# Transformer block: layer norm, QK-normed rotary causal attention, quantised feed-forward

A Trainium2 kernel in raw Bass, and a series of changes to it. Each change is traced through the code, then its result is given.

The kernel runs four batches, each in four steps, one per group of heads, and overlaps the work of neighbouring steps and batches. The tensor engine projects, transposes, scores and attends into PSUM tensors of 2 KiB per partition. The scalar and vector engines evacuate them, often as a high part and a remainder, and the GpSimd engine does the rotary products and the last two of the eight steps that quantise the activations. Each engine has its own hand-written stream, with the first and last batch peeled off around a `Fori` loop. Nothing but counting semaphores orders one stream against another, so every wait value must match the increments that its producers make.

## The inputs

The reference program's inputs, by name, type and shape:

~~~text
L0_attn_x: float32 [4, 512, 512]
L0_attn_w_qkv: float32 [512, 1536]
L0_attn_w_out: float32 [512, 512]
L0_attn_q_gamma: float32 [32]
L0_attn_k_gamma: float32 [32]
L0_ffn_weight: float32 [512, 512]
~~~

## The kernel

This version passes the check below. Parts that the changes do not touch are left out, as marked.

~~~python
from contextlib import ExitStack
import numpy as np
import concourse.bass as bass
from concourse import mybir
ALU = mybir.AluOpType
ACT = mybir.ActivationFunctionType
AX = mybir.AxisListType
F32 = mybir.dt.float32
F32R = mybir.dt.float32r
BF16 = mybir.dt.bfloat16
I32 = mybir.dt.int32
P = 128
B, N, D = 4, 512, 512
HD = 32
HALF = HD // 2
HG = P // HD
G = D // P
TT = N // P
QKV_G = 3 * P
SPLIT_ROWS = 3 * HD
SHIFT_ROW = SPLIT_ROWS
LN_EPS = 1e-5
RMS_EPS = 1e-6
THETA = 10000.0
NEG = -1e30
# ... lines 26 to 28 left out
EXPONENT_BITS = 0x7F800000
SM_SCALE = 1.0 / float(np.sqrt(HD))
S_UNITS = ([(0, (0, 1, 2, 3))] + [(1, (0, 1)), (1, (2, 3))]
           + [(2, (j,)) for j in range(HG)] + [(3, (j,)) for j in range(HG)])
NS = len(S_UNITS)
ST_UNITS = ([[(j, 0, 0)] for j in range(HG)]
            + [[(j, 1, 0), (j, 3, N - P)] for j in range(HG)]
            + [[(j, 2, 0), (j + 1, 2, N // 2)] for j in (0, 2)])
NST = len(ST_UNITS)
STACKS = 6
QC = 8
QC_V = 6
OUT_AT = {(0, 3): 0, (0, 4): 1, (1, 0): 2, (1, 1): 3}
H_AT = ((), (), (0, 1), (2, 3), ())
Q8_AT = (0, 3)
FFN_AT = (1, 4)
SCORES_AT = (0, 1, 2, 4, 5, 6, 7, 9, 10, 11, 12)
MAX_AT = 14
def ffn_bank(t, g):
    return (t % 2 + 1 + g) % 4
# ... lines 49 to 55 left out
def build_program(nc, x, w_qkv, w_out, q_gamma, k_gamma, w_ffn, rope, out):
    with ExitStack() as ctx:
        def sb(name, shape, dt=F32):
            return ctx.enter_context(nc.sbuf_tensor(name, shape, dt))
        def ps(name, shape, dt=F32):
            return ctx.enter_context(nc.psum_tensor(name, shape, dt))
        def sem(name):
            return ctx.enter_context(nc.semaphore(name))
# ... lines 64 to 99 left out
        bounce = nc.dram_tensor("bounce", (2, 2, 2, P, N), F32, kind="Internal").ap()
# ... lines 101 to 121 left out
        sp_ = [ps(f"sp{i}", [P, 512]) for i in range(2)]
        tp = [ps(f"tp{i}", [P, 512]) for i in range(2)]
        pv = ps("pv", [P, 512])
        dn = ps("dn", [P, 512])
        slot = gp + sp_
        s_wload = [sem(f"w_loaded{i}") for i in range(G)]
        s_tload = sem("tables_loaded")
        s_const = sem("constants_ready")
        s_ident = sem("identity_ready")
        s_pool_c = sem("constants_step")
        s_const_v = sem("vector_constants_ready")
        s_fold = sem("tables_folded")
        s_whi = sem("wqkv_hi_ready")
# ... lines 135 to 198 left out
        wffn_stage = [x1[:, 3, :], prob[:, 9, :], att[:], v[:, 3].rearrange("p t n -> p (t n)")]
        def of_groups(w, lo, hi):
            return w.rearrange("p (c n) -> p c n", c=3)[:, :, lo * P:hi * P]
        W_PARTS = ((0, 1), (1, 2), (2, G))
        def f(ap):
            return ap.bitcast(F32)
        def quant_bufs(t, tail=False):
            if tail and t >= 2:
                return prob[:, 2 * t, :], prob[:, 2 * t + 1, :]
            return (xh[:, 2, :], xh[:, 3, :]) if t % 2 else (y[:], mag[:])
        def summed(n):
            return n + 1
        def batches(eng, body):
            body(0, True, False)
            with eng.Fori(1, B - 1) as b:
                body(b, False, False)
            body(B - 1, False, True)
        block = ctx.enter_context(nc.Block())
        @block.sync
        def _(q):
            x_t = x.rearrange("b (t p) d -> b p t d", p=P)
            out_t = out.rearrange("b (t p) d -> b t p d", p=P)
            def stack(s, hg):
                for i, (src, ready) in enumerate(((qkT_hi, s_qk_hi), (qkT_lo, s_qk_lo))):
                    q.wait_ge(ready, 2 * (s + 1))
                    q.dma_start(bounce[hg % 2, i].rearrange("c p n -> p c n"), f(src[:])).then_inc(s_bounce[i], 16)
                for r, i in ((0, 0), (1, 0), (2, 0), (2, 1), (1, 1), (0, 1)):
                    part = int((r, i) in ((2, 0), (1, 1)))
                    q.wait_ge(s_bounce[part], 16 * (s + 1))
                    q.dma_start(f((q_stack, k_stack)[i][r * HD:(r + 1) * HD, hg % 2, :, :]),
                                bounce[hg % 2, part, i].rearrange("(j p) n -> p j n", p=HD)).then_inc(s_stack, 16)
            def store(p, tiles):
                for t in tiles:
                    q.wait_ge(s_acc, summed(G * (4 * p + t + 1)))
                    q.dma_start(out_t[bass.ds(p, 1), t].rearrange("o p d -> p (o d)"),
                                x1[:, t, :]).then_inc(s_out, 16)
            q.dma_start(xh[:], x_t[0]).then_inc(s_x, 16)
            for i in range(G):
                q.dma_start(wq_stage[i], w_qkv[i * P:(i + 1) * P, :]).then_inc(s_wload[i], 16)
            q.dma_start(table, rope).then_inc(s_tload, 16)
            q.dma_start(gamma[:, 0, :], q_gamma.rearrange("(o n) -> o n", o=1).to_broadcast([P, HD])).then_inc(s_tload, 16)
            q.dma_start(gamma[:, 1, :], k_gamma.rearrange("(o n) -> o n", o=1).to_broadcast([P, HD])).then_inc(s_tload, 16)
            for t in range(TT):
                q.dma_start(wffn_stage[t], w_ffn[t * P:(t + 1) * P, :]).then_inc(s_wffn_ld, 16)
            stack(0, 0)
            def body(b, first, last):
                for hg in range(G):
                    s = 4 * b + hg
                    if not (last and hg == 3):
                        stack(s + 1, (hg + 1) % G)
                    if first and hg == 0:
                        q.wait_ge(s_wq_T, G)
                        q.dma_start(x1[:], w_out.rearrange("(g p) n -> p g n", p=P)).then_inc(s_wout_ld, 16)
                    if first and hg == 3:
                        q.wait_ge(s_wout_lo, 1)
                    if hg == 3:
                        if not first:
                            store(b - 1, range(TT))
                            q.wait_ge(s_out, 16 * TT * b)
                        q.dma_start(x1[:], x_t[bass.ds(b, 1)].rearrange("o p t d -> p (o t) d")).then_inc(s_x1l, 16)
            batches(q, body)
            store(B - 1, range(TT))
            q.wait_ge(s_out, 16 * B * TT)
        @block.tensor
        def _(pe):
# ... lines 264 to 269 left out
            def banks_free(s):
                pe.wait_ge(s_mneg, s + 1)
                pe.wait_ge(s_raw, min(TT * (s + 3), TT * G * B) if isinstance(s, int) else TT * (s + 3))
            def step_start(b, hg, first, last):
                s = 4 * b + hg
                if hg == 1 and first:
                    pe.wait_ge(s_wffn_lo, G)
                if first and hg == 0:
                    pe.wait_ge(s_wffn_lo, G - 1)
                    pe.wait_ge(s_wlo, G * len(W_PARTS))
                    return
                banks_free(s - 1)
                if hg == 0:
                    pe.wait_ge(s_acc, summed(G * TT * (b - 1)))
                if hg == 1 and not first:
# ... lines 285 to 291 left out
            def transpose_h(b, t):
                pe.wait_ge(s_h, TT * b + t + 1)
                if isinstance(b, int) and b == 0:
                    pass
                elif isinstance(b, int) and b == 1:
                    if t == 0:
                        banks_free(1)
                else:
                    pe.wait_ge(s_x1, TT * (b - 2) + t + 1)
                for g in range(G):
                    mm = pe.transpose(slot[t][:, g * P:(g + 1) * P], xh[:, t, g * P:(g + 1) * P], ident[:])
                mm.then_inc(s_hT, 1)
            def project(s, hg, t, blocks=range(G)):
                if blocks[0] == 0 and t >= 2:
                    pe.wait_ge(s_raw, TT * s + t - 1)
                a_hi, a_lo = hT_hi[:, t], hT_lo[:, t]
                dst = gp[t % 2][:, 0:QKV_G]
                w_hi, w_lo = (w.rearrange("p g (c n) -> p g c n", c=3)[:, :, :, hg * P:(hg + 1) * P]
                              for w in (wqkv_hi[:], wqkv_lo[:]))
                for i in blocks:
                    pe.matmul(dst, a_hi[:, i, :], w_hi[:, i], start=(i == 0), stop=False)
                    pe.matmul(dst, a_hi[:, i, :], w_lo[:, i], start=False, stop=False)
                    mm = pe.matmul(dst, a_lo[:, i, :], w_hi[:, i], start=False, stop=(i == G - 1))
                if blocks[-1] == G - 1:
                    mm.then_inc(s_qkv, 1)
            def transpose_qk(s):
                pe.wait_ge(s_rope, s + 1)
                if not (isinstance(s, int) and s < 2):
                    pe.wait_ge(s_exp, NST * (s - 1))
                for i in range(2):
                    for t in range(TT):
                        mm = pe.transpose(tp[i][:, t * P:(t + 1) * P], rot[:, t, i * P:(i + 1) * P], ident[:])
                    mm.then_inc(s_qkT, 1)
            def scores(s, hg, u):
                t, heads = S_UNITS[u]
                if u == 0:
                    pe.wait_ge(s_stack, 16 * STACKS * (s + 1))
                if not (isinstance(s, int) and s == 0 and u < 2):
                    pe.wait_ge(s_max, NS * s + u - 1)
                bank = sp_[(NS * hg + u) % 2]
                q_st, k_st = q_stack[0:SPLIT_ROWS, hg % 2], k_stack[0:SPLIT_ROWS, hg % 2]
                width = (t + 1) * P
                for i in range(len(heads)):
                    pe.matmul(bank[:, i * width + t * P:(i + 1) * width], ident_bf[:], mask_q[:], start=(i == 0), stop=False,
                              skip_group_check=True)
                for i, j in enumerate(heads):
                    lo = i * width
                    mm = pe.matmul(bank[:, lo:lo + width], q_st[:, j, t * P:(t + 1) * P],
                                   k_st[:, j, 0:width], start=False, stop=True,
                                   skip_group_check=True)
                mm.then_inc(s_S, 1)
            def transpose_max(s, hg):
                pe.wait_ge(s_max, NS * (s + 1))
                pe.transpose(sp_[0][0:HG * TT, 0:P], rowmax[:, hg % 2, :], ident[:]).then_inc(s_mT, 1)
            def t_scores(s, hg, v, more1):
                if v == 0:
                    pe.wait_ge(s_m, 16 * (s + 1))
                if v < 2 and more1:
                    pe.wait_ge(s_qk_lo, 2 * (s + 1) + v + 1)
                else:
                    pe.wait_ge(s_exp, NST * s + v - 1)
                bank = tp[v % 2]
                q_st, k_st = q_stack[0:SHIFT_ROW + 1, hg % 2], k_stack[0:SHIFT_ROW + 1, hg % 2]
                for i, (j, kt, lo) in enumerate(ST_UNITS[v]):
                    pe.matmul(bank[:, lo:lo + P], ident_bf[:], mask_k[:], start=(i == 0), stop=False,
                              skip_group_check=True)
                for j, kt, lo in ST_UNITS[v]:
                    width = N - kt * P
                    mm = pe.matmul(bank[:, lo:lo + width], k_st[:, j, kt * P:(kt + 1) * P],
                                   q_st[:, j, kt * P:N], start=False, stop=True,
                                   skip_group_check=True)
                mm.then_inc(s_T, 1)
            def attend(s, hg, units, need, first_chunk, last_chunk, sums=(False, True)):
                pe.wait_ge(s_exp, NST * s + need)
                if first_chunk and not (isinstance(s, int) and s == 0):
# ... lines 367 to 380 left out
                if True in sums:
                    mm.then_inc(s_pv, 1)
            def out_proj(p, t, s):
                if t == 0:
                    pe.wait_ge(s_att_lo, G * (p + 1))
                if t in (0, 2):
                    banks_free(s)
                cols = slice(t * P, (t + 1) * P)
                split_product(slot[t][:], lambda i: attT_hi[:, i, cols], lambda i: attT_lo[:, i, cols],
                              lambda i: wout_hi[:, i, :], lambda i: wout_lo[:, i, :], G).then_inc(s_op, 1)
            def transpose_q8(p, t, s):
                n = TT * p + t
                pe.wait_ge(s_q[t], QC * (p + 1))
                if t == 0 or (t == 2 and s is not None):
                    banks_free(s)
                elif t == 2:
                    pe.wait_ge(s_acc, summed(G * (n - 1) + 3))
                else:
                    pe.wait_ge(s_acc, summed(G * (n - 1) + 1))
                for g in range(G):
                    mm = pe.transpose(slot[t % 2][:].bitcast(BF16)[:, g * P:(g + 1) * P],
                                      q8[:, t % 2, g * P:(g + 1) * P], ident_bf[:])
                mm.then_inc(s_qT, 1)
            def ffn(p, t):
                n = TT * p + t
                pe.wait_ge(s_qTc, n + 1)
                for g in range(G):
# ... lines 408 to 412 left out
                    pe.matmul(bank[:], q8T[:, g, :], wffn_hi[:, g, :], start=True, stop=False)
                    pe.matmul(bank[:], q8T[:, g, :], wffn_lo[:, g, :], start=False, stop=True).then_inc(s_ff, 1)
            def transpose_wffn(t):
                pe.wait_ge(s_wq, (QC + 1) * (t + 1))
                if t < 2:
                    pe.wait_ge(s_raw, TT * 2)
                for g in range(G):
                    mm = pe.transpose(slot[t][:, g * P:(g + 1) * P], wffn_stage[t][:, g * P:(g + 1) * P], ident[:])
                mm.then_inc(s_wq_T, 1)
            def slot_work(b, hg, k, first, last):
                s = 4 * b + hg
                if not first and (hg, k) in OUT_AT:
                    out_proj(b - 1, OUT_AT[hg, k], s)
                if hg == 1 and not last:
                    for t in H_AT[k]:
                        transpose_h(b + 1, t)
                if first and hg == 0 and k == 3:
                    banks_free(s)
                    transpose_wffn(TT - 1)
                if hg >= 2 and not first and k in Q8_AT:
                    transpose_q8(b - 1, 2 * (hg - 2) + Q8_AT.index(k), s)
                if hg >= 2 and not first and k in FFN_AT:
                    ffn(b - 1, 2 * (hg - 2) + FFN_AT.index(k))
            def body(b, first, last):
                for hg in range(G):
                    s = 4 * b + hg
                    more1 = not (last and hg == 3)
                    more2 = not (last and hg >= 2)
                    step_start(b, hg, first, last)
                    for c in range(G * TT):
                        if more2:
                            project(s + 2, (hg + 2) % G, c // G, [c % G])
                        if c == G and more1:
                            transpose_qk(s + 1)
                        if c in SCORES_AT:
                            scores(s, hg, SCORES_AT.index(c))
                        if c == MAX_AT:
                            transpose_max(s, hg)
                    if not (first and hg == 0):
                        attend(s - 1, (hg - 1) % G, range(4, 8), 8, False, False)
                        attend(s - 1, (hg - 1) % G, range(8, 10), 10, False, True)
                    for k in range(5):
                        slot_work(b, hg, k, first, last)
                        t_scores(s, hg, 2 * k, more1)
                        t_scores(s, hg, 2 * k + 1, more1)
                        if k == 2:
                            attend(s, hg, range(0, 4), 4, True, False, (False,))
                    attend(s, hg, range(0, 4), 4, False, False, (True,))
# ... lines 461 to 466 left out
                project(0, 0, t)
            pe.wait_ge(s_raw, TT)
            pe.wait_ge(s_wlo, 2 * G)
            for t in range(TT):
                project(1, 1, t)
            transpose_qk(0)
            for t in range(TT - 1):
                transpose_wffn(t)
            pe.wait_ge(s_const_v, 1)
            pe.wait_ge(s_const, 1)
            batches(pe, body)
            last = G * B - 1
            attend(last, 3, range(4, 8), 8, False, False)
# ... lines 480 to 498 left out
        def _(act):
            x_t = x.rearrange("b (t p) d -> b p t d", p=P)
            def h_hi(b, t):
                act.wait_ge(s_hT, TT * b + t + 1)
                if t == 0 and not (isinstance(b, int) and b == 0):
                    act.wait_ge(s_qkv, TT * G * b)
                act.copy(hT_hi[:, t, :, :].rearrange("p g n -> p (g n)"), slot[t][:]).then_inc(s_hT_hi, 1)
            def copy_qkv(s, hg, t):
                act.wait_ge(s_qkv, TT * s + t + 1)
                if t == 0 and not (isinstance(s, int) and s == 0):
                    act.wait_ge(s_rsum, s)
                if t == 0 and not (isinstance(s, int) and s < 4):
                    act.wait_ge(s_pv, 3 * (s - 3))
                act.copy(qk[:, t, :], gp[t % 2][:, 0:2 * P]).then_inc(s_qk, 1)
                act.copy(v[:, hg, t, :], gp[t % 2][:, 2 * P:3 * P]).then_inc(s_raw, 1)
            def square(s):
                act.wait_ge(s_qk, TT * (s + 1))
                if isinstance(s, int) and s == 0:
                    act.wait_ge(s_fold, 6)
                act.activation(tmp[:], qk[:], ACT.Square).then_inc(s_sq, 1)
            def qk_hi(s):
                for i in range(2):
                    act.wait_ge(s_qkT, 2 * s + i + 1)
                    if i == 0 and not (isinstance(s, int) and s == 0):
                        act.wait_ge(s_bounce[0], 16 * s)
                    act.copy(qkT_hi[:, i, :], tp[i][:]).then_inc(s_qk_hi, 1)
# ... lines 525 to 527 left out
                    act.wait_ge(s_pv, 3 * (s - 1) + v // 4 + 1)
                act.activation(prob[:, v, :], tp[v % 2][:], ACT.Exp, scale=SM_SCALE).then_inc(s_exp, 1)
            def att_hi(s, hg):
                act.wait_ge(s_att, s + 1)
                act.copy(attT_hi[:, hg, :], att[:]).then_inc(s_att_hi, 1)
            def ln_apply(b):
                act.wait_ge(s_nm, b + 1)
                for t in range(TT):
                    act.activation(xh[:, t, :], xh[:, t, :], ACT.Identity, bias=ln_nm[:, t:t + 1],
                                   scale=ln_rs[:, t:t + 1]).then_inc(s_h, 1)
            def ffn_ln_apply(p, t, tail=False):
                act.wait_ge(s_fnm, p + 1)
                dst, _ = quant_bufs(t, tail)
                if tail and t == 2:
                    act.wait_ge(s_pv, 3 * G * B)
                act.activation(dst, x1[:, t, :], ACT.Identity, bias=f_nm[:, t:t + 1],
                               scale=f_rs[:, t:t + 1]).then_inc(s_h2, 1)
            def wffn_split_hi(t):
                act.wait_ge(s_wq_T, t + 1)
                act.copy(wffn_hi[:, :, t * P:(t + 1) * P],
                         slot[t][:].rearrange("p (g n) -> p g n", g=G)).then_inc(s_wffn_hi, 1)
            def q8_copy(p, t):
                n = TT * p + t
                act.wait_ge(s_qT, 2 + n + 1)
                act.copy(q8T[:].rearrange("p g n -> p (g n)"), slot[t % 2][:].bitcast(BF16)[:, 0:D]).then_inc(s_qTc, 1)
            def slot_work(b, hg, k, first, last):
                if hg == 1 and not last:
                    for t in H_AT[k]:
                        h_hi(b + 1, t)
                if first and hg == 0 and k == 3:
                    wffn_split_hi(TT - 1)
                if hg >= 2 and not first and k in Q8_AT:
                    q8_copy(b - 1, 2 * (hg - 2) + Q8_AT.index(k))
            def body(b, first, last):
                for hg in range(G):
                    s = 4 * b + hg
                    more2 = not (last and hg >= 2)
                    if hg == 0 and not last:
                        act.wait_ge(s_hT, TT * (b + 1))
                        act.dma_start(xh[:], x_t[bass.ds(b + 1, 1)].rearrange("o p t d -> p (o t) d")).then_inc(s_x, 16)
                    if hg >= 2 and not first:
                        ffn_ln_apply(b - 1, 2 * (hg - 2))
                    if more2:
                        copy_qkv(s + 2, (hg + 2) % G, 0)
                    if not (last and hg == 3):
                        qk_hi(s + 1)
                    if hg >= 2 and not first:
                        ffn_ln_apply(b - 1, 2 * (hg - 2) + 1)
                    if more2:
                        for t in range(1, TT - 1):
                            copy_qkv(s + 2, (hg + 2) % G, t)
                    act.wait_ge(s_mT, s + 1)
                    if not (first and hg == 0):
                        act.wait_ge(s_m, 16 * s)
                    act.mul(negmax[:], sp_[0][0:HG * TT, 0:P], -1.0).then_inc(s_mneg, 1)
                    act.wait_ge(s_mneg, s + 1)
                    act.dma_start(f(q_stack[SHIFT_ROW:SHIFT_ROW + 1, hg % 2, :, :]), f(negmax[:])).then_inc(s_m, 16)
                    if more2:
                        copy_qkv(s + 2, (hg + 2) % G, TT - 1)
                        square(s + 2)
                    for k in range(5):
                        slot_work(b, hg, k, first, last)
                        exp(s, 2 * k)
                        exp(s, 2 * k + 1)
                        if k == 1 and hg == 0 and not first:
                            att_hi(s - 1, (hg - 1) % G)
                    if hg == 0 and not last:
                        ln_apply(b + 1)
                    if first and hg == 1:
                        act.wait_ge(s_wout_ld, 16)
                        act.copy(wout_hi[:], x1[:]).then_inc(s_wout_hi, 1)
                    if hg > 0:
                        if hg == 1 and not first:
                            act.wait_ge(s_op, TT * b)
                        att_hi(s - 1, (hg - 1) % G)
            def split_hi(lo, hi, i):
                act.copy(of_groups(wqkv_hi[:, i, :], lo, hi), of_groups(wq_stage[i], lo, hi)).then_inc(s_whi, 1)
            ln_apply(0)
            for i in range(G):
                act.wait_ge(s_wload[i], 16)
                split_hi(*W_PARTS[0], i)
                h_hi(0, i)
            for part in (1, 2):
                for i in range(G):
                    split_hi(*W_PARTS[part], i)
            for t in range(TT):
                copy_qkv(0, 0, t)
            square(0)
            for t in range(TT):
                copy_qkv(1, 1, t)
            qk_hi(0)
            square(1)
            for t in range(TT - 1):
                wffn_split_hi(t)
            act.wait_ge(s_wlo, G * len(W_PARTS))
            batches(act, body)
            att_hi(G * B - 1, 3)
            for t in range(TT):
                ffn_ln_apply(B - 1, t, True)
# ... lines 627 to 629 left out
        def _(dve):
            def ln_stats(b):
                dve.wait_ge(s_x, 16 * (b + 1))
                for t in range(TT):
                    dve.bn_stats(ln_st[:, t, :], xh[:, t, :]).then_inc(s_st, 1)
                dve.wait_ge(s_st, TT * (b + 1))
                dve.tensor_copy(wait_v[:], ones[:, 0:1])
                for t in range(TT):
                    dve.bn_aggr(ln_mv[:, t, :], ln_st[:, t, :]).then_inc(s_mv, 1)
                dve.wait_ge(s_mv, TT * (b + 1))
                dve.tensor_scalar(ln_var[:], ln_mv[:, :, 1], LN_EPS, None, ALU.add).then_inc(s_var, 1)
            def ln_shift(b):
                dve.wait_ge(s_rs, b + 1)
                dve.scalar_tensor_tensor(out=ln_nm[:], in0=ln_mv[:, :, 0], scalar=-1.0, in1=ln_rs[:],
                                         op0=ALU.mult, op1=ALU.mult).then_inc(s_nm, 1)
            def h_lo(b, tiles):
                for t in tiles:
                    dve.wait_ge(s_hT_hi, TT * b + t + 1)
                    dve.tensor_tensor(hT_lo[:, t, :, :].rearrange("p g n -> p (g n)"), slot[t][:],
                                      f(hT_hi[:, t, :, :]).rearrange("p g n -> p (g n)"),
                                      ALU.subtract).then_inc(s_hT_lo, 1)
            def square_sums(s):
                dve.wait_ge(s_sq, s + 1)
                dve.tensor_reduce(ss[:], tmp[:].rearrange("p t (h n) -> p (t h) n", n=HD), AX.X, ALU.add).then_inc(s_ss, 1)
                dve.wait_ge(s_ss, s + 1)
                dve.tensor_scalar(ssv[:], ss[:], 1.0 / HD, RMS_EPS, ALU.mult, ALU.add).then_inc(s_ssv, 1)
            def rotated(s):
                dve.wait_ge(s_sin, 4 * (s + 1))
                dve.wait_ge(s_cos, 2 * (s + 1))
                dve.tensor_tensor(rot[:], rot[:], tmp[:], ALU.add).then_inc(s_rsum, 1)
            def qk_lo(s):
                for i in range(2):
                    dve.wait_ge(s_qk_hi, 2 * s + i + 1)
                    if i == 0 and not (isinstance(s, int) and s == 0):
                        dve.wait_ge(s_bounce[1], 16 * s)
                    dve.tensor_tensor(qkT_lo[:, i, :], tp[i][:], f(qkT_hi[:, i, :]), ALU.subtract).then_inc(s_qk_lo, 1)
            def row_max(s, hg, u):
                if u == 0 and not (isinstance(s, int) and s < 2):
# ... lines 668 to 672 left out
                src = sp_[(NS * hg + u) % 2][:, 0:w * len(heads)].rearrange("p (j n) -> p j n", n=w)
                dve.tensor_reduce(m[:, heads[0]:heads[-1] + 1, t], src, AX.X, ALU.max).then_inc(s_max, 1)
            def normalise(s, k):
                if k == 0:
                    dve.wait_ge(s_pv, 3 * (s + 1))
                    if not (isinstance(s, int) and s == 0):
                        dve.wait_ge(s_att_lo, s)
                    dve.transpose(att[:], dn[:]).then_inc(s_dt, 1)
                elif k == 1:
                    dve.wait_ge(s_dt, s + 1)
                    dve.reciprocal(den_r[:], att[:].rearrange("p (c n) -> p c n", n=HD)[:, :, 0]).then_inc(s_dr, 1)
                elif k == 2:
                    dve.wait_ge(s_dr, s + 1)
                    dve.transpose(att[:], den_r[:].unsqueeze(2).to_broadcast([P, N // HD, HD])).then_inc(s_db, 1)
                else:
                    dve.wait_ge(s_db, s + 1)
                    dve.tensor_tensor(att[:], pv[:], att[:], ALU.mult).then_inc(s_att, 1)
            def quantise(k, src, scale, done, at, y=y[:], mag=mag[:]):
                blk = src.rearrange("p (g n) -> p g n", g=G)
                if k > 0:
                    dve.wait_ge(done, at + k)
                if k == 0:
                    i = dve.tensor_reduce(amax[:], blk, AX.X, ALU.max, apply_absolute_value=True)
# ... lines 696 to 704 left out
                else:
                    i = dve.tensor_scalar(mag, mag, FP8_MIN_NORMAL, ROUND_4BIT, ALU.max, ALU.mult)
                i.then_inc(done, 1)
            def ffn_moments(p):
                dve.wait_ge(s_fst, 9 * p + TT)
# ... lines 710 to 714 left out
            def ffn_shift(p):
                dve.wait_ge(s_frs, p + 1)
                dve.scalar_tensor_tensor(out=f_nm[:], in0=f_mv[:, :, 0], scalar=-1.0, in1=f_rs[:],
                                         op0=ALU.mult, op1=ALU.mult).then_inc(s_fnm, 1)
            def ffn_quant(p, t, k, tail=False):
                if k == 0:
                    dve.wait_ge(s_h2, TT * p + t + 1)
                val, step = quant_bufs(t, tail)
                quantise(k, val, scl[:, t, :], s_q[t], QC * p, val, step)
            def ffn_sum(p, t):
                n = TT * p + t
                for g in range(G):
# ... lines 727 to 730 left out
                    dve.scalar_tensor_tensor(out=a, in0=slot[ffn_bank(t, g)][:], scalar=scl[:, t, g:g + 1],
                                             in1=a, op0=ALU.mult, op1=ALU.add).then_inc(s_acc, 1)
            def out_sum(p, t):
                if t == 0:
# ... lines 735 to 737 left out
            def ffn_stats(p, t):
                dve.wait_ge(s_x1, TT * p + t + 1)
                dve.bn_stats(f_st[:, t, :], x1[:, t, :]).then_inc(s_fst, 1)
            def wffn_quant(t):
                if t == 0:
                    dve.wait_ge(s_wffn_ld, 16 * TT)
                at = (QC + 1) * t
                for k in range(QC_V):
                    quantise(k, wffn_stage[t], scl[:, 0, :], s_wq, at)
                dve.wait_ge(s_wq, at + QC_V)
                dve.tensor_tensor(y[:], y[:], mag[:], ALU.add).then_inc(s_wq, 1)
                dve.wait_ge(s_wq, at + QC_V + 1)
                dve.tensor_tensor(y[:], y[:], mag[:], ALU.subtract).then_inc(s_wq, 1)
                dve.wait_ge(s_wq, at + QC)
                dve.tensor_tensor(wffn_stage[t].rearrange("p (g n) -> p g n", g=G), y[:].rearrange("p (g n) -> p g n", g=G),
                                  scl[:, 0, :].unsqueeze(2).to_broadcast([P, G, P]), ALU.mult).then_inc(s_wq, 1)
                dve.wait_ge(s_wq, at + QC + 1)
            def wffn_split(t):
                dve.wait_ge(s_wffn_hi, t + 1)
                cols = slice(t * P, (t + 1) * P)
                dve.tensor_tensor(wffn_lo[:, :, cols], slot[t][:].rearrange("p (g n) -> p g n", g=G),
                                  f(wffn_hi[:, :, cols]), ALU.subtract).then_inc(s_wffn_lo, 1)
            def body(b, first, last):
                for hg in range(G):
                    s = 4 * b + hg
                    more2 = not (last and hg >= 2)
                    quant = [2 * (hg - 2), 2 * (hg - 2) + 1] if hg >= 2 and not first else []
                    for u in range(NS):
                        row_max(s, hg, u)
                        if u == 5 and not (last and hg == 3):
                            qk_lo(s + 1)
                        if hg == 2 and u == 0 and not first:
                            ffn_shift(b - 1)
                        if quant and 1 <= u <= QC_V:
                            ffn_quant(b - 1, quant[0], u - 1)
                        if quant and u > QC_V:
                            ffn_quant(b - 1, quant[1], u - QC_V - 1)
                    if hg == 0 and not last:
                        ln_stats(b + 1)
                    if quant:
                        for k in range(NS - 1 - QC_V, QC_V):
                            ffn_quant(b - 1, quant[1], k)
                    for k in range(4):
                        if k == 0 and more2:
                            square_sums(s + 2)
                        if not (first and hg == 0):
                            normalise(s - 1, k)
                    if first and hg == 0:
                        wffn_quant(TT - 1)
                        wffn_split(TT - 1)
                    if hg == 0 and not last:
                        ln_shift(b + 1)
                    if quant:
                        ffn_sum(b - 1, quant[0])
                    if more2:
                        rotated(s + 2)
                    if hg == 0 and not first:
                        for t in (0, 1):
                            out_sum(b - 1, t)
                            ffn_stats(b - 1, t)
                    if first and hg == 2:
                        dve.wait_ge(s_wout_hi, 1)
                        dve.tensor_tensor(wout_lo[:], x1[:], f(wout_hi[:]), ALU.subtract).then_inc(s_wout_lo, 1)
                    if hg == 1:
                        if not first:
                            for t in (2, 3):
                                out_sum(b - 1, t)
                                ffn_stats(b - 1, t)
                            ffn_moments(b - 1)
                        if not last:
                            h_lo(b + 1, range(TT))
                    if quant:
                        ffn_sum(b - 1, quant[1])
            dve.memset(ones[:], 1.0).then_inc(s_const_v, 1)
            dve.wait_ge(s_const_v, 1)
            dve.memset(wait_v[:], 0.0).then_inc(s_acc, 1)
            for i in range(2):
                dve.memset(q8[:, i, 0:2], 0.0).then_inc(s_qT, 1)
            ln_stats(0)
            ln_shift(0)
            h_lo(0, range(TT))
            def split_lo(part):
                lo, hi = W_PARTS[part]
                for i in range(G):
                    dve.wait_ge(s_whi, G * part + i + 1)
                    dve.tensor_tensor(of_groups(wqkv_lo[:, i, :], lo, hi), of_groups(wq_stage[i], lo, hi),
                                      f(of_groups(wqkv_hi[:, i, :], lo, hi)), ALU.subtract).then_inc(s_wlo, 1)
            split_lo(0)
            split_lo(1)
            dve.wait_ge(s_tload, 48)
            for i in range(2):
                dve.tensor_tensor(rope_c[:, i], table[:, 0], gamma[:, i, :].unsqueeze(1).to_broadcast([P, TT, HD]),
                                  ALU.mult).then_inc(s_fold, 1)
                for h in range(2):
                    dve.tensor_tensor(rope_s[:, i, :, h * HALF:(h + 1) * HALF], table[:, 1, :, h * HALF:(h + 1) * HALF],
                                      gamma[:, i, (1 - h) * HALF:(2 - h) * HALF].unsqueeze(1).to_broadcast([P, TT, HALF]),
                                      ALU.mult).then_inc(s_fold, 1)
            dve.wait_ge(s_fold, 6)
            split_lo(2)
            wffn_quant(0)
            square_sums(0)
            rotated(0)
            wffn_quant(1)
            qk_lo(0)
            square_sums(1)
            wffn_quant(2)
            rotated(1)
            for t in range(TT - 1):
                wffn_split(t)
            batches(dve, body)
            for k in range(4):
                normalise(G * B - 1, k)
            p = B - 1
            for t in range(TT):
                out_sum(p, t)
# ... lines 853 to 861 left out
        def _(pool):
            def power(dst, src, done):
                pool.tensor_tensor(dst, src, half_neg[:, 0:src.shape[-1]], ALU.pow).then_inc(done, 1)
            def cos_part(s):
                raw = qk[:].rearrange("p t (i j n) -> p t i j n", i=2, j=HG)
                r = rot[:].rearrange("p t (i j n) -> p t i j n", i=2, j=HG)
                pool.wait_ge(s_qk, TT * (s + 1))
                if not (isinstance(s, int) and s == 0):
                    pool.wait_ge(s_qkT, 2 * s)
                for i in range(2):
                    cos = rope_c[:, i, :, :].unsqueeze(2).to_broadcast([P, TT, HG, HD])
                    pool.tensor_tensor(r[:, :, i], raw[:, :, i], cos, ALU.mult).then_inc(s_cos, 1)
            def sin_part(s):
                raw = qk[:].rearrange("p t (i j n) -> p t i j n", i=2, j=HG)
                t4 = tmp[:].rearrange("p t (i j n) -> p t i j n", i=2, j=HG)
                pool.wait_ge(s_ss, s + 1)
                for i in range(2):
                    for h in range(2):
                        src = raw[:, :, i, :, (1 - h) * HALF:(2 - h) * HALF]
                        sin = rope_s[:, i, :, h * HALF:(h + 1) * HALF].unsqueeze(2).to_broadcast([P, TT, HG, HALF])
                        pool.tensor_tensor(t4[:, :, i, :, h * HALF:(h + 1) * HALF], src, sin, ALU.mult).then_inc(s_sin, 1)
            def head_norm(s):
                pool.wait_ge(s_ssv, s + 1)
                if not (isinstance(s, int) and s == 0):
                    pool.wait_ge(s_rope, s)
                power(rs[:], ssv[:], s_rrs)
                pool.wait_ge(s_rsum, s + 1)
                pool.wait_ge(s_rrs, s + 1)
                r = rot[:].rearrange("p t (h n) -> p (t h) n", n=HD)
                pool.tensor_tensor(r, r, rs[:].unsqueeze(2).to_broadcast([P, 2 * HG * TT, HD]), ALU.mult).then_inc(s_rope, 1)
            def round_fp8(p, t, tail=False):
                val, step = quant_bufs(t, tail)
                q, at = s_q[t], QC * p + QC_V
                pool.wait_ge(q, at)
                pool.tensor_tensor(val, val, step, ALU.add).then_inc(q, 1)
                pool.wait_ge(q, at + 1)
                pool.wait_ge(s_qT, TT * p + t + 1)
                pool.tensor_tensor(q8[:, t % 2, :], val, step, ALU.subtract).then_inc(q, 1)
            def att_lo(s, hg):
                pool.wait_ge(s_att_hi, s + 1)
                pool.tensor_tensor(attT_lo[:, hg, :], att[:], f(attT_hi[:, hg, :]), ALU.subtract).then_inc(s_att_lo, 1)
            def ln_power(b):
                pool.wait_ge(s_var, b + 1)
                power(ln_rs[:], ln_var[:], s_rs)
            def ffn_power(p):
                pool.wait_ge(s_fst, 9 * (p + 1))
                power(f_rs[:], f_var[:], s_frs)
            def body(b, first, last):
                for hg in range(G):
                    s = 4 * b + hg
                    if hg == 0 and not last:
                        ln_power(b + 1)
                    if hg == 2 and not first:
                        ffn_power(b - 1)
                    t = 2 * (hg - 2)
                    if hg >= 2 and not first:
                        round_fp8(b - 1, t)
                    if not (last and hg >= 2):
                        cos_part(s + 2)
                    if hg == 0 and not first:
                        att_lo(s - 1, (hg - 1) % G)
                    if not (last and hg >= 2):
                        sin_part(s + 2)
                    if hg >= 2 and not first:
                        round_fp8(b - 1, t + 1)
                    if not (last and hg >= 2):
                        head_norm(s + 2)
                    if hg > 0:
                        att_lo(s - 1, (hg - 1) % G)
            def step(ins, count=[0]):
                count[0] += 1
                ins.then_inc(s_pool_c, 1)
# ... lines 934 to 945 left out
            step(pool.memset(f(k_stack[SHIFT_ROW:SHIFT_ROW + HD, :, :, :]), 1.0))
            pool.affine_select(mask_k[:], mask_k[:], pattern=[[1, P]], compare_op=ALU.is_ge, fill=NEG,
                               base=0, channel_multiplier=-1).then_inc(s_const, 1)
            pool.wait_ge(s_fold, 6)
            for g in range(2):
                cos_part(g)
                sin_part(g)
                head_norm(g)
            batches(pool, body)
            att_lo(G * B - 1, 3)
            ffn_power(B - 1)
            for t in range(TT):
                round_fp8(B - 1, t, True)
_NAMES = ["L0_attn_x", "L0_attn_w_qkv", "L0_attn_w_out", "L0_attn_q_gamma", "L0_attn_k_gamma", "L0_ffn_weight"]
def kernel(**inputs):
# ... lines 961 to 967 left out
    args = [nc.dram_tensor(n, a.shape, _mybir.dt.from_np(a.dtype), kind="ExternalInput").ap() for n, a in arrays.items()]
    args.append(nc.dram_tensor("out_0", (B, N, D), _mybir.dt.float32, kind="ExternalOutput").ap())
# ... lines 970 to 973 left out
~~~

## The check

Each version is built for the chip and then run in the instruction-level simulator with its race detector on. The run must end, and the outputs must be finite and agree with the reference within bounds. A version can fail by a data race (a PSUM bank conflict among them), a semaphore race, a deadlock, NaN or inf, wrong values, a read of memory that it has not written, or a refusal by the build. The simulator fills memory that was never written with NaN and refuses most reads of bytes that still belong to an earlier tile.

## Change 1, to the kernel above

~~~diff
--- before.py
+++ after.py
@@ -331,9 +331,10 @@
                 bank = sp_[(NS * hg + u) % 2]
                 q_st, k_st = q_stack[0:SPLIT_ROWS, hg % 2], k_stack[0:SPLIT_ROWS, hg % 2]
                 width = (t + 1) * P
-                for i in range(len(heads)):
-                    pe.matmul(bank[:, i * width + t * P:(i + 1) * width], ident_bf[:], mask_q[:], start=(i == 0), stop=False,
-                              skip_group_check=True)
+                n = len(heads)
+                pe.matmul(bank[:, 0:n * width].rearrange("p (j n) -> p j n", n=width)[:, :, t * P:width],
+                          ident_bf[:], mask_q[:].unsqueeze(1).to_broadcast([P, n, P]), start=True, stop=False,
+                          skip_group_check=True)
                 for i, j in enumerate(heads):
                     lo = i * width
                     mm = pe.matmul(bank[:, lo:lo + width], q_st[:, j, t * P:(t + 1) * P],
~~~

This replaces the per-head mask matmuls in `scores` with one matmul that writes the diagonal block of every head through a strided view, with `mask_q` broadcast over heads. Two things are to be checked: whether the view of `bank` names exactly the columns the separate matmuls wrote, and whether the single `start=True` leaves each later score matmul adding on mask columns and overwriting elsewhere.

`S_UNITS` holds four kinds of entry. For `(0, (0, 1, 2, 3))`, `width` is 128 and `n` is 4, so `[:, :, t * P:width]` takes four whole blocks, columns 0:512. For `t` = 1, `width` is 256 and `n` is 2, and the view takes 128:256 and 384:512. For `t` = 2 and 3, `n` is 1 and the view takes 256:384 and 384:512. The removed slices `i * width + t * P:(i + 1) * width` name the same columns. The broadcast mask supplies at most 4 × 128 = 512 columns, which one matmul may stream.

The bank is `[P, 512]` in float32, 2 KiB per partition. The Trainium skill, page "PSUM — Partial Sum Buffer", states that a starting matmul clears the written-bits of the whole bank and that a strided output sets them only on the columns it addresses. Bits then stand on the diagonal blocks alone. Each score matmul has `start=False` and its own range `lo:lo + width`. It adds on its last 128 columns and overwrites the `t * P` columns before them. Matmuls complete in program order, so the mask is there first.

Verdict: it passes the check.

Result: the version passed the check.

## Change 2, on top of change 1

~~~diff
--- before.py
+++ after.py
@@ -125,6 +125,7 @@
         dn = ps("dn", [P, 512])
         slot = gp + sp_
         s_wload = [sem(f"w_loaded{i}") for i in range(G)]
+        s_wrest = sem("w_rest_loaded")
         s_tload = sem("tables_loaded")
         s_const = sem("constants_ready")
         s_ident = sem("identity_ready")
@@ -213,6 +214,15 @@
             with eng.Fori(1, B - 1) as b:
                 body(b, False, False)
             body(B - 1, False, True)
+        def sin_part(eng, s):
+            raw = qk[:].rearrange("p t (i j n) -> p t i j n", i=2, j=HG)
+            t4 = tmp[:].rearrange("p t (i j n) -> p t i j n", i=2, j=HG)
+            eng.wait_ge(s_ss, s + 1)
+            for i in range(2):
+                for h in range(2):
+                    src = raw[:, :, i, :, (1 - h) * HALF:(2 - h) * HALF]
+                    sin = rope_s[:, i, :, h * HALF:(h + 1) * HALF].unsqueeze(2).to_broadcast([P, TT, HG, HALF])
+                    eng.tensor_tensor(t4[:, :, i, :, h * HALF:(h + 1) * HALF], src, sin, ALU.mult).then_inc(s_sin, 1)
         block = ctx.enter_context(nc.Block())
         @block.sync
         def _(q):
@@ -233,8 +243,9 @@
                     q.dma_start(out_t[bass.ds(p, 1), t].rearrange("o p d -> p (o d)"),
                                 x1[:, t, :]).then_inc(s_out, 16)
             q.dma_start(xh[:], x_t[0]).then_inc(s_x, 16)
-            for i in range(G):
-                q.dma_start(wq_stage[i], w_qkv[i * P:(i + 1) * P, :]).then_inc(s_wload[i], 16)
+            for lo, hi, done in ((0, 1, s_wload), (1, G, [s_wrest] * G)):
+                for i in range(G):
+                    q.dma_start(of_groups(wq_stage[i], lo, hi), of_groups(w_qkv[i * P:(i + 1) * P, :], lo, hi)).then_inc(done[i], 16)
             q.dma_start(table, rope).then_inc(s_tload, 16)
             q.dma_start(gamma[:, 0, :], q_gamma.rearrange("(o n) -> o n", o=1).to_broadcast([P, HD])).then_inc(s_tload, 16)
             q.dma_start(gamma[:, 1, :], k_gamma.rearrange("(o n) -> o n", o=1).to_broadcast([P, HD])).then_inc(s_tload, 16)
@@ -603,11 +614,12 @@
                         att_hi(s - 1, (hg - 1) % G)
             def split_hi(lo, hi, i):
                 act.copy(of_groups(wqkv_hi[:, i, :], lo, hi), of_groups(wq_stage[i], lo, hi)).then_inc(s_whi, 1)
-            ln_apply(0)
             for i in range(G):
                 act.wait_ge(s_wload[i], 16)
                 split_hi(*W_PARTS[0], i)
+            for i in range(G):
                 h_hi(0, i)
+            act.wait_ge(s_wrest, 16 * G)
             for part in (1, 2):
                 for i in range(G):
                     split_hi(*W_PARTS[part], i)
@@ -815,7 +827,10 @@
             for i in range(2):
                 dve.memset(q8[:, i, 0:2], 0.0).then_inc(s_qT, 1)
             ln_stats(0)
-            ln_shift(0)
+            dve.wait_ge(s_rs, 1)
+            for t in range(TT):
+                dve.tensor_scalar(xh[:, t, :], xh[:, t, :], ln_mv[:, t, 0:1], ln_rs[:, t:t + 1],
+                                  ALU.subtract, ALU.mult).then_inc(s_h, 1)
             h_lo(0, range(TT))
             def split_lo(part):
                 lo, hi = W_PARTS[part]
@@ -837,12 +852,14 @@
             split_lo(2)
             wffn_quant(0)
             square_sums(0)
+            sin_part(dve, 0)
             rotated(0)
             wffn_quant(1)
             qk_lo(0)
             square_sums(1)
+            sin_part(dve, 1)
+            rotated(1)
             wffn_quant(2)
-            rotated(1)
             for t in range(TT - 1):
                 wffn_split(t)
             batches(dve, body)
@@ -872,15 +889,6 @@
                 for i in range(2):
                     cos = rope_c[:, i, :, :].unsqueeze(2).to_broadcast([P, TT, HG, HD])
                     pool.tensor_tensor(r[:, :, i], raw[:, :, i], cos, ALU.mult).then_inc(s_cos, 1)
-            def sin_part(s):
-                raw = qk[:].rearrange("p t (i j n) -> p t i j n", i=2, j=HG)
-                t4 = tmp[:].rearrange("p t (i j n) -> p t i j n", i=2, j=HG)
-                pool.wait_ge(s_ss, s + 1)
-                for i in range(2):
-                    for h in range(2):
-                        src = raw[:, :, i, :, (1 - h) * HALF:(2 - h) * HALF]
-                        sin = rope_s[:, i, :, h * HALF:(h + 1) * HALF].unsqueeze(2).to_broadcast([P, TT, HG, HALF])
-                        pool.tensor_tensor(t4[:, :, i, :, h * HALF:(h + 1) * HALF], src, sin, ALU.mult).then_inc(s_sin, 1)
             def head_norm(s):
                 pool.wait_ge(s_ssv, s + 1)
                 if not (isinstance(s, int) and s == 0):
@@ -922,7 +930,7 @@
                     if hg == 0 and not first:
                         att_lo(s - 1, (hg - 1) % G)
                     if not (last and hg >= 2):
-                        sin_part(s + 2)
+                        sin_part(pool, s + 2)
                     if hg >= 2 and not first:
                         round_fp8(b - 1, t + 1)
                     if not (last and hg >= 2):
@@ -950,7 +958,6 @@
             pool.wait_ge(s_fold, 6)
             for g in range(2):
                 cos_part(g)
-                sin_part(g)
                 head_norm(g)
             batches(pool, body)
             att_lo(G * B - 1, 3)
~~~

This splits the `w_qkv` load in two, normalises the first batch on the vector engine instead of through `ln_shift(0)` and `ln_apply(0)`, and moves the first two `sin_part` calls there. Two things are to be checked: whether the `ln_shift` calls that remain raise `s_nm` to every value `ln_apply` waits for, and whether `sin_part(dve, s)` overwrites `tmp` only after `square_sums(s)` has read it.

With `ln_shift(0)` gone, the calls left are `ln_shift(b + 1)` in the vector body at `hg == 0` for `b` = 0, 1, 2. Each adds one to `s_nm`, so batch 0 leaves it at 1 and the total is 3. `ln_apply(b)` still has `act.wait_ge(s_nm, b + 1)`, and its calls for batches 1, 2 and 3 wait for 2, 3 and 4.

`ln_apply(1)` closes step 0 of batch 0 on the Activation stream and needs 2. The second increment belongs to `ln_shift(2)`, in the vector body of batch 1. Before it, in batch 0 at `hg` = 1, the vector engine meets `qk_lo(2)`, which waits for `s_qk_hi` at 5. `qk_hi(0)` and `qk_hi(1)` have raised that to 4, and `qk_hi(2)` stands behind `ln_apply(1)`. Activation waits on vector and vector on Activation.

`sin_part` starts with `eng.wait_ge(s_ss, s + 1)`. `s_ss` rises when the `tensor_reduce` in `square_sums(s)` has read `tmp`, so that overwrite is ordered. The circle on `s_nm` remains, and the run cannot end.

Verdict: it deadlocks.

Result: the version deadlocked.

~~~text
DeadlockException: Deadlock detected!
simulate(): machine quiescent with 44 timeline(s) still parked — deadlock:
  core 0 I-103: parked on SemWait { wait: SyncWait { sync_type: semaphore, id: 143, ant_name: Some("qkT_hi_ready"), wait_mode: sem_ge_imm, wait_value: Some(6), wait_reg: None }, receive_overhead_ns: 0 }
  core 0 I-3480: parked on SemWait { wait: SyncWait { sync_type: semaphore, id: 126, ant_name: Some("ln_shift"), wait_mode: sem_ge_imm, wait_value: Some(2), wait_reg: None }, receive_overhead_ns: 8 }
  core 0 I-3481: parked on DeviceAcquire { device: Engine { engine: Activation, component: WAIT_STAGE }, role: OTHER, parts: DeviceParts { mask: 65535, mode: 0 } }
  core 0 I-3482: parked on DeviceAcquire { device: Engine { engine: Activation, component: WAIT_STAGE }, role: OTHER, parts: DeviceParts { mask: 65535, mode: 0 } }
[cut]
~~~

## Change 3, on top of change 1

~~~diff
--- before.py
+++ after.py
@@ -125,6 +125,7 @@
         dn = ps("dn", [P, 512])
         slot = gp + sp_
         s_wload = [sem(f"w_loaded{i}") for i in range(G)]
+        s_wrest = sem("w_rest_loaded")
         s_tload = sem("tables_loaded")
         s_const = sem("constants_ready")
         s_ident = sem("identity_ready")
@@ -213,6 +214,15 @@
             with eng.Fori(1, B - 1) as b:
                 body(b, False, False)
             body(B - 1, False, True)
+        def sin_part(eng, s):
+            raw = qk[:].rearrange("p t (i j n) -> p t i j n", i=2, j=HG)
+            t4 = tmp[:].rearrange("p t (i j n) -> p t i j n", i=2, j=HG)
+            eng.wait_ge(s_ss, s + 1)
+            for i in range(2):
+                for h in range(2):
+                    src = raw[:, :, i, :, (1 - h) * HALF:(2 - h) * HALF]
+                    sin = rope_s[:, i, :, h * HALF:(h + 1) * HALF].unsqueeze(2).to_broadcast([P, TT, HG, HALF])
+                    eng.tensor_tensor(t4[:, :, i, :, h * HALF:(h + 1) * HALF], src, sin, ALU.mult).then_inc(s_sin, 1)
         block = ctx.enter_context(nc.Block())
         @block.sync
         def _(q):
@@ -233,8 +243,9 @@
                     q.dma_start(out_t[bass.ds(p, 1), t].rearrange("o p d -> p (o d)"),
                                 x1[:, t, :]).then_inc(s_out, 16)
             q.dma_start(xh[:], x_t[0]).then_inc(s_x, 16)
-            for i in range(G):
-                q.dma_start(wq_stage[i], w_qkv[i * P:(i + 1) * P, :]).then_inc(s_wload[i], 16)
+            for lo, hi, done in ((0, 1, s_wload), (1, G, [s_wrest] * G)):
+                for i in range(G):
+                    q.dma_start(of_groups(wq_stage[i], lo, hi), of_groups(w_qkv[i * P:(i + 1) * P, :], lo, hi)).then_inc(done[i], 16)
             q.dma_start(table, rope).then_inc(s_tload, 16)
             q.dma_start(gamma[:, 0, :], q_gamma.rearrange("(o n) -> o n", o=1).to_broadcast([P, HD])).then_inc(s_tload, 16)
             q.dma_start(gamma[:, 1, :], k_gamma.rearrange("(o n) -> o n", o=1).to_broadcast([P, HD])).then_inc(s_tload, 16)
@@ -353,9 +364,10 @@
                     pe.wait_ge(s_exp, NST * s + v - 1)
                 bank = tp[v % 2]
                 q_st, k_st = q_stack[0:SHIFT_ROW + 1, hg % 2], k_stack[0:SHIFT_ROW + 1, hg % 2]
-                for i, (j, kt, lo) in enumerate(ST_UNITS[v]):
-                    pe.matmul(bank[:, lo:lo + P], ident_bf[:], mask_k[:], start=(i == 0), stop=False,
-                              skip_group_check=True)
+                n, step = len(ST_UNITS[v]), max(1, ST_UNITS[v][-1][2] // P)
+                pe.matmul(bank[:].rearrange("p (a n) -> p a n", n=P)[:, 0:(n - 1) * step + 1:step, :],
+                          ident_bf[:], mask_k[:].unsqueeze(1).to_broadcast([P, n, P]), start=True, stop=False,
+                          skip_group_check=True)
                 for j, kt, lo in ST_UNITS[v]:
                     width = N - kt * P
                     mm = pe.matmul(bank[:, lo:lo + width], k_st[:, j, kt * P:(kt + 1) * P],
@@ -532,7 +544,7 @@
                 act.wait_ge(s_att, s + 1)
                 act.copy(attT_hi[:, hg, :], att[:]).then_inc(s_att_hi, 1)
             def ln_apply(b):
-                act.wait_ge(s_nm, b + 1)
+                act.wait_ge(s_nm, b)
                 for t in range(TT):
                     act.activation(xh[:, t, :], xh[:, t, :], ACT.Identity, bias=ln_nm[:, t:t + 1],
                                    scale=ln_rs[:, t:t + 1]).then_inc(s_h, 1)
@@ -603,11 +615,12 @@
                         att_hi(s - 1, (hg - 1) % G)
             def split_hi(lo, hi, i):
                 act.copy(of_groups(wqkv_hi[:, i, :], lo, hi), of_groups(wq_stage[i], lo, hi)).then_inc(s_whi, 1)
-            ln_apply(0)
             for i in range(G):
                 act.wait_ge(s_wload[i], 16)
                 split_hi(*W_PARTS[0], i)
+            for i in range(G):
                 h_hi(0, i)
+            act.wait_ge(s_wrest, 16 * G)
             for part in (1, 2):
                 for i in range(G):
                     split_hi(*W_PARTS[part], i)
@@ -815,7 +828,10 @@
             for i in range(2):
                 dve.memset(q8[:, i, 0:2], 0.0).then_inc(s_qT, 1)
             ln_stats(0)
-            ln_shift(0)
+            dve.wait_ge(s_rs, 1)
+            for t in range(TT):
+                dve.tensor_scalar(xh[:, t, :], xh[:, t, :], ln_mv[:, t, 0:1], ln_rs[:, t:t + 1],
+                                  ALU.subtract, ALU.mult).then_inc(s_h, 1)
             h_lo(0, range(TT))
             def split_lo(part):
                 lo, hi = W_PARTS[part]
@@ -837,12 +853,14 @@
             split_lo(2)
             wffn_quant(0)
             square_sums(0)
+            sin_part(dve, 0)
             rotated(0)
             wffn_quant(1)
             qk_lo(0)
             square_sums(1)
+            sin_part(dve, 1)
+            rotated(1)
             wffn_quant(2)
-            rotated(1)
             for t in range(TT - 1):
                 wffn_split(t)
             batches(dve, body)
@@ -872,15 +890,6 @@
                 for i in range(2):
                     cos = rope_c[:, i, :, :].unsqueeze(2).to_broadcast([P, TT, HG, HD])
                     pool.tensor_tensor(r[:, :, i], raw[:, :, i], cos, ALU.mult).then_inc(s_cos, 1)
-            def sin_part(s):
-                raw = qk[:].rearrange("p t (i j n) -> p t i j n", i=2, j=HG)
-                t4 = tmp[:].rearrange("p t (i j n) -> p t i j n", i=2, j=HG)
-                pool.wait_ge(s_ss, s + 1)
-                for i in range(2):
-                    for h in range(2):
-                        src = raw[:, :, i, :, (1 - h) * HALF:(2 - h) * HALF]
-                        sin = rope_s[:, i, :, h * HALF:(h + 1) * HALF].unsqueeze(2).to_broadcast([P, TT, HG, HALF])
-                        pool.tensor_tensor(t4[:, :, i, :, h * HALF:(h + 1) * HALF], src, sin, ALU.mult).then_inc(s_sin, 1)
             def head_norm(s):
                 pool.wait_ge(s_ssv, s + 1)
                 if not (isinstance(s, int) and s == 0):
@@ -922,7 +931,7 @@
                     if hg == 0 and not first:
                         att_lo(s - 1, (hg - 1) % G)
                     if not (last and hg >= 2):
-                        sin_part(s + 2)
+                        sin_part(pool, s + 2)
                     if hg >= 2 and not first:
                         round_fp8(b - 1, t + 1)
                     if not (last and hg >= 2):
@@ -950,7 +959,6 @@
             pool.wait_ge(s_fold, 6)
             for g in range(2):
                 cos_part(g)
-                sin_part(g)
                 head_norm(g)
             batches(pool, body)
             att_lo(G * B - 1, 3)
~~~

This moves the first batch's normalisation and the first two `sin_part` calls to the vector engine, splits the `w_qkv` load, lowers the `s_nm` wait, and merges the `t_scores` masks. Two things are to be checked: whether `s_nm` at `b` means that `ln_shift(b)` has finished, and whether the stepped slice of `bank` selects exactly the `lo` blocks of every entry in `ST_UNITS`.

The remaining `ln_shift` calls are for batches 1, 2 and 3, each adding one to `s_nm`, so the increment of `ln_shift(b)` is the `b`-th. `ln_apply` is now called for the same three batches and waits for exactly `b`. `ln_shift(b)` itself waits for `s_rs` at `b + 1`, so both `ln_nm` and `ln_rs` are ready. Batch 0 is normalised by the vector engine after `dve.wait_ge(s_rs, 1)` and after the `s_mv` wait in `ln_stats(0)`. Its four `s_h` increments replace those of `ln_apply(0)`.

`bank` is viewed as four blocks of 128. For `[(j, 0, 0)]`, `n` is 1, `step` is `max(1, 0)` = 1, and `0:1:1` picks block 0. For `[(j, 1, 0), (j, 3, N - P)]`, `step` is 384 // 128 = 3, and `0:4:3` picks blocks 0 and 3, columns 0 and 384. For the last kind `step` is 2, and `0:3:2` picks blocks 0 and 2, columns 0 and 256. These are all the `lo` values. The one `start=True` clears the bank and sets bits on those blocks only, so the score matmuls add there and overwrite elsewhere.

Verdict: it passes the check.

Result: the version passed the check.

## Change 4, on top of change 3

~~~diff
--- before.py
+++ after.py
@@ -38,7 +38,7 @@
 STACKS = 6
 QC = 8
 QC_V = 6
-OUT_AT = {(0, 3): 0, (0, 4): 1, (1, 0): 2, (1, 1): 3}
+OUT_AT = {(0, 4): (0, 1), (1, 0): (2,), (1, 1): (3,)}
 H_AT = ((), (), (0, 1), (2, 3), ())
 Q8_AT = (0, 3)
 FFN_AT = (1, 4)
@@ -286,7 +286,7 @@
                 if hg == 1 and first:
                     pe.wait_ge(s_wffn_lo, G)
                 if first and hg == 0:
-                    pe.wait_ge(s_wffn_lo, G - 1)
+                    pe.wait_ge(s_wffn_lo, 2)
                     pe.wait_ge(s_wlo, G * len(W_PARTS))
                     return
                 banks_free(s - 1)
@@ -435,7 +435,8 @@
             def slot_work(b, hg, k, first, last):
                 s = 4 * b + hg
                 if not first and (hg, k) in OUT_AT:
-                    out_proj(b - 1, OUT_AT[hg, k], s)
+                    for t in OUT_AT[hg, k]:
+                        out_proj(b - 1, t, s)
                 if hg == 1 and not last:
                     for t in H_AT[k]:
                         transpose_h(b + 1, t)
@@ -483,7 +484,7 @@
             for t in range(TT):
                 project(1, 1, t)
             transpose_qk(0)
-            for t in range(TT - 1):
+            for t in range(2):
                 transpose_wffn(t)
             pe.wait_ge(s_const_v, 1)
             pe.wait_ge(s_const, 1)
@@ -567,8 +568,8 @@
                 if hg == 1 and not last:
                     for t in H_AT[k]:
                         h_hi(b + 1, t)
-                if first and hg == 0 and k == 3:
-                    wffn_split_hi(TT - 1)
+                if first and hg == 0 and k in (2, 3):
+                    wffn_split_hi(k)
                 if hg >= 2 and not first and k in Q8_AT:
                     q8_copy(b - 1, 2 * (hg - 2) + Q8_AT.index(k))
             def body(b, first, last):
@@ -631,7 +632,7 @@
                 copy_qkv(1, 1, t)
             qk_hi(0)
             square(1)
-            for t in range(TT - 1):
+            for t in range(2):
                 wffn_split_hi(t)
             act.wait_ge(s_wlo, G * len(W_PARTS))
             batches(act, body)
@@ -797,8 +798,9 @@
                         if not (first and hg == 0):
                             normalise(s - 1, k)
                     if first and hg == 0:
-                        wffn_quant(TT - 1)
-                        wffn_split(TT - 1)
+                        wffn_quant(3)
+                        for t in (2, 3):
+                            wffn_split(t)
                     if hg == 0 and not last:
                         ln_shift(b + 1)
                     if quant:
@@ -860,9 +862,9 @@
             square_sums(1)
             sin_part(dve, 1)
             rotated(1)
+            for t in range(2):
+                wffn_split(t)
             wffn_quant(2)
-            for t in range(TT - 1):
-                wffn_split(t)
             batches(dve, body)
             for k in range(4):
                 normalise(G * B - 1, k)
@@ -926,14 +928,13 @@
                     t = 2 * (hg - 2)
                     if hg >= 2 and not first:
                         round_fp8(b - 1, t)
+                        round_fp8(b - 1, t + 1)
                     if not (last and hg >= 2):
                         cos_part(s + 2)
                     if hg == 0 and not first:
                         att_lo(s - 1, (hg - 1) % G)
                     if not (last and hg >= 2):
                         sin_part(pool, s + 2)
-                    if hg >= 2 and not first:
-                        round_fp8(b - 1, t + 1)
                     if not (last and hg >= 2):
                         head_norm(s + 2)
                     if hg > 0:
~~~

This moves the third `w_ffn` tile's split into the first step, issues `out_proj` tiles 0 and 1 together, and runs the second `round_fp8` earlier. Two things are to be checked: whether every `wffn_split_hi` has a matching `transpose_wffn` to raise `s_wq_T` and fill its `slot`, and whether the earlier `round_fp8(b - 1, t + 1)` waits on nothing that needs later pool work.

On the tensor engine the opening section now calls `transpose_wffn(t)` for `range(2)`, and `slot_work` still has `k == 3` with `transpose_wffn(TT - 1)`. That is tiles 0, 1 and 3: three increments of `s_wq_T`. Activation calls `wffn_split_hi` four times, the last two at `k in (2, 3)`, and waits for 1, 2, 3 and 4.

`wffn_split_hi(2)` passes on the count 3 that tile 3 raised, and copies `slot[2]`, where no `w_ffn` tile was transposed. That second fault leaves wrong values in `wffn_hi`. At `k` = 3, `wffn_split_hi(3)` waits for 4, and no call is left to supply it. `q.wait_ge(s_wq_T, G)` waits for the same 4. On the vector engine `wffn_split(3)` needs `s_wffn_hi` at 4, `rotated(2)` stands behind it, and pool's `head_norm(2)` waits for `s_rsum` at 3.

The earlier `round_fp8` needs six vector increments of its `s_q` and the transpose of the tile two before it. Neither needs later pool work, and batch 0 never reaches it.

Verdict: it deadlocks.

Result: the version deadlocked.

~~~text
DeadlockException: Deadlock detected!
simulate(): machine quiescent with 44 timeline(s) still parked — deadlock:
  core 0 I-101: parked on SemWait { wait: SyncWait { sync_type: semaphore, id: 118, ant_name: Some("wffn_transposed"), wait_mode: sem_ge_imm, wait_value: Some(4), wait_reg: None }, receive_overhead_ns: 0 }
  core 0 I-3393: parked on SemWait { wait: SyncWait { sync_type: semaphore, id: 118, ant_name: Some("wffn_transposed"), wait_mode: sem_ge_imm, wait_value: Some(4), wait_reg: None }, receive_overhead_ns: 8 }
  core 0 I-3395: parked on DeviceAcquire { device: Engine { engine: Activation, component: WAIT_STAGE }, role: OTHER, parts: DeviceParts { mask: 65535, mode: 0 } }
  core 0 I-3397: parked on DeviceAcquire { device: Engine { engine: Activation, component: WAIT_STAGE }, role: OTHER, parts: DeviceParts { mask: 65535, mode: 0 } }
[cut]
~~~
